# A change to a kernel

A Trainium2 kernel in Tile. Each change is traced through the code before it is run; then its result is given, and at the end why.

## The inputs

From the reference program:

~~~python
kernel_name = 'mk_conv_preact_d4_conv_nhwc64_595e38'
~~~

The reference program's inputs, by name, type and shape:

~~~text
x: float32 [4, 256, 64, 64]
L0_conv_w1a: float32 [256, 256]
L0_conv_b1a: float32 [256]
L0_conv_w2a: float32 [256, 256]
L0_conv_b2a: float32 [256]
L0_conv_w1b: float32 [256, 256]
L0_conv_b1b: float32 [256]
L0_conv_w2b: float32 [256, 256]
L0_conv_b2b: float32 [256]
L0_conv_qkv_w: float32 [768, 256]
L0_conv_qkv_b: float32 [768]
L0_conv_wo_w: float32 [256, 256]
L0_conv_wo_b: float32 [256]
L0_conv_lepe_w: float32 [256, 1, 3, 3]
L0_conv_lepe_b: float32 [256]
L1_conv_w1a: float32 [256, 256]
L1_conv_b1a: float32 [256]
L1_conv_w2a: float32 [256, 256]
L1_conv_b2a: float32 [256]
L1_conv_w1b: float32 [256, 256]
L1_conv_b1b: float32 [256]
L1_conv_w2b: float32 [256, 256]
L1_conv_b2b: float32 [256]
L1_conv_qkv_w: float32 [768, 256]
L1_conv_qkv_b: float32 [768]
L1_conv_wo_w: float32 [256, 256]
L1_conv_wo_b: float32 [256]
L1_conv_lepe_w: float32 [256, 1, 3, 3]
L1_conv_lepe_b: float32 [256]
L2_conv_pe: float32 [4096, 256]
L2_conv_order: int32 [4096]
L2_conv_norm_w: float32 [256]
L2_conv_norm_b: float32 [256]
L2_conv_in_proj_w: float32 [1024, 256]
L2_conv_conv_w: float32 [512, 4]
L2_conv_conv_b: float32 [512]
L2_conv_x_proj_w: float32 [48, 512]
L2_conv_dt_proj_w: float32 [512, 16]
L2_conv_dt_proj_b: float32 [512]
L2_conv_A_log: float32 [512, 16]
L2_conv_D: float32 [512]
L2_conv_out_proj_w: float32 [256, 512]
L3_conv_ln_g: float32 [256]
L3_conv_ln_b: float32 [256]
L3_conv_ln1_g: float32 [64]
L3_conv_ln1_b: float32 [64]
L3_conv_in_proj_w: float32 [64, 256]
L3_conv_conv_w: float32 [128, 4]
L3_conv_conv_b: float32 [128]
L3_conv_x_proj_w: float32 [128, 36]
L3_conv_dt_proj_w: float32 [4, 128]
L3_conv_dt_proj_b: float32 [128]
L3_conv_A_log: float32 [128, 16]
L3_conv_Dparam: float32 [128]
L3_conv_out_proj_w: float32 [128, 64]
L3_conv_skip_scale: float32 [1]
L3_conv_fc1_w: float32 [64, 256]
L3_conv_fc1_b: float32 [256]
L3_conv_fc2_w: float32 [256, 64]
L3_conv_fc2_b: float32 [64]
L3_conv_outc_w: float32 [256, 256]
L3_conv_bn_g: float32 [256]
L3_conv_bn_b: float32 [256]
L3_conv_bn_m: float32 [256]
L3_conv_bn_v: float32 [256]
~~~

## The kernel

This version passes the check below. Parts that the changes do not touch are left out, as marked.

~~~python
from contextlib import ExitStack
import concourse.bass as bass
import concourse.tile as tile
from concourse import mybir
from concourse.masks import make_identity
from concourse._compat import with_exitstack
F32 = mybir.dt.float32
BF16 = mybir.dt.bfloat16
U32 = mybir.dt.uint32
AF = mybir.ActivationFunctionType
ALU = mybir.AluOpType
AX = mybir.AxisListType
# ... lines 13 to 15 left out
P = 128
NB = 4
C = 256
S = 64
T = S * S
NW = 8
# ... lines 22 to 28 left out
B1A, B2A, B1B, B2B, BQ, BK, BV, BO, LEPE_B, LEPE_W = 0, 2, 4, 6, 8, 10, 12, 14, 16, 18
ATT_VEC = LEPE_W + 18
# ... lines 31 to 35 left out
class Net:
    def __init__(self, tc, ctx):
# ... lines 38 to 44 left out
        nc.vector.tensor_scalar(self.minus, self.ident, -1.0, None, ALU.mult)
# ... lines 46 to 48 left out
        nc.vector.memset(self.one_gn, 1.0 / (2 * S * C))
# ... lines 50 to 56 left out
        nc.vector.tensor_tensor(pick, self.ident[:, 0:DS], self.ident[:, 32 : 32 + DS], ALU.add)
        self.pick = const.tile([P, DS], BF16, name="pick")
        nc.vector.tensor_tensor(self.pick, pick, self.ident[:, 64 : 64 + DS], ALU.add)
        self.eps = const.tile([P, 1], F32, name="eps")
        nc.vector.memset(self.eps, 1e-5)
    def attention_layers(self, x, w_drams, v_drams):
        tc, nc = self.tc, self.nc
        with ExitStack() as ctx:
            wp = ctx.enter_context(tc.tile_pool(name="at_w", bufs=1))
            big = ctx.enter_context(tc.tile_pool(name="at_b", bufs=1))
            norm = ctx.enter_context(tc.tile_pool(name="at_n", bufs=2))
# ... lines 68 to 70 left out
            y = big.tile([P, 2, S, S], F32, name="att_y")
            ywin = big.tile([P, 2, NW, NW], F32, name="att_ywin")
            vimg = big.tile([P, 2, S + 10, S + 2], F32, name="vimg")
            nc.gpsimd.memset(vimg[:, :, :, 0 : S + 2 : S + 1], 0.0)
            nc.gpsimd.memset(vimg[:, :, S + 9 : S + 10, :], 0.0)
            qbuf = [
                [big.tile([P, 2, NW, 2, 64], F32, name=f"q{i}{m}") for m in range(2)]
                for i in range(2)
            ]
            for t in qbuf[0] + qbuf[1]:
                for r in range(0, P, 32):
                    nc.gpsimd.memset(t[r : r + 32, :, :, 1 - r // 32 % 2, :], 0.0)
            layers = []
            for i in range(2):
                vec = wp.tile([P, ATT_VEC], F32, name=f"att_v{i}")
                nc.sync.dma_start(vec, v_drams[i])
                half_b2b = wp.tile([P, 2], F32, name=f"half_b2b{i}")
                nc.vector.tensor_scalar(half_b2b, vec[:, B2B : B2B + 2], 0.5, None, ALU.mult)
                neg_bq = wp.tile([P, 2], F32, name=f"neg_bq{i}")
                nc.vector.tensor_scalar(neg_bq, vec[:, BQ : BQ + 2], -SCALE, None, ALU.mult)
                layers.append(dict(
                    vec=vec, half_b2b=half_b2b, neg_bq=neg_bq, xn={},
                    w=w_drams[i].rearrange("(k p) n -> p k n", p=P),
                ))
            def load_scan_weights(lay):
                lay["wa"] = wp.tile([P, 2, 4 * C], F32, tag="wa", name="att_wa")
                nc.sync.dma_start(lay["wa"], lay["w"][:, :, 0 : 4 * C])
            def load_attention_weights(lay):
                lay["wb"] = wp.tile([P, 2, 4 * C], F32, tag="wb", name="att_wb")
                nc.sync.dma_start(lay["wb"], lay["w"][:, :, 4 * C :])
            strip = [slice(s * 8, s * 8 + 8) for s in range(NW)]
            def gn(lay, s, psum):
                xs = x.rearrange("p (c h w) -> p c w h", c=2, w=S)[:, :, strip[s], :]
                box = {}
                def wide(t):
                    return t.rearrange("p (o w u) -> p o w u", o=1, u=1).to_broadcast([P, 2, 8, S])
                def columns(tag, part):
                    ps = psum().tile([P, NT], F32, tag="mm", name=f"gn_{tag}")
                    nc.tensor.matmul(
                        ps[:, 0:8], self.one_gn,
                        part.rearrange("p (g o) -> p g o", o=1).to_broadcast([P, 4, 2]),
                        start=True, stop=True,
                    )
                    return ps[:, 0:8]
                def sums():
                    box["s1"] = self.small.tile([P, 4], F32, tag="gn_s1", name="gn_s1")
                    xr = x.rearrange("p (n w) -> p n w", w=S)[:, :, strip[s]]
                    nc.vector.tensor_reduce(
                        box["s1"], xr.rearrange("p n (g t) -> p g n t", t=2), AX.XY, ALU.add
                    )
                def center():
                    pm = columns("pm", box["s1"])
                    mean = self.small.tile([P, 8], F32, tag="gn_mean", name="gn_mean")
                    nc.vector.tensor_copy(mean, pm)
                    lay["xn"][s] = xn = norm.tile([P, 2, 8, S], F32, tag="xn", name="att_xn")
                    nc.gpsimd.tensor_tensor(xn, xs, wide(mean), ALU.subtract)
                def square():
                    sq = norm.tile([P, 2, 8 * S], F32, tag="sq", name="gn_sq", bufs=1)
                    nc.scalar.activation(
                        sq, lay["xn"][s].rearrange("p c w h -> p c (w h)"), AF.Square
                    )
                    box["s2"] = self.small.tile([P, 4], F32, tag="gn_s2", name="gn_s2")
                    nc.vector.tensor_reduce(
                        box["s2"], sq.rearrange("p c (g n) -> p g c n", g=4), AX.XY, ALU.add
                    )
                def scale():
                    pv = columns("pv", box["s2"])
                    rstd = self.small.tile([P, 8], F32, tag="gn_rstd", name="gn_rstd")
                    nc.vector.tensor_scalar(rstd, pv, 1e-5, None, ALU.add)
                    nc.gpsimd.tensor_tensor(
                        rstd, rstd, self.minus_half.to_broadcast([P, 8]), ALU.pow
                    )
                    xn = lay["xn"][s]
                    nc.gpsimd.tensor_tensor(xn, xn, wide(rstd), ALU.mult)
                return sums, center, square, scale
            def conv(psum, w, w0, src, m):
                ps = psum.tile([P, NT], F32, tag="mm", name="conv_ps")
                for k in range(2):
                    nc.tensor.matmul(
                        ps, w[:, k, w0 + m * P : w0 + (m + 1) * P], src[:, k],
                        start=(k == 0), stop=(k == 1),
                    )
# ... lines 153 to 158 stand in the diff
                        out = acc = vimg[:, m, 8 * s : 8 * s + 8, 1 : S + 1]
                        if psum:
                            if kh == 0 and kw == 0:
                                box[m] = psum.tile([P, NT], F32, tag="lp", name="lp", bufs=1)
                            acc = box[m].rearrange("p (w h) -> p w h", h=S)
                            if kh < 2 or kw < 2:
                                out = acc
# ... lines 166 to 177 stand in the diff
                return [tap(m, kh, kw) for m in range(2) for kh in range(3) for kw in range(3)]
            kvd = dram.tile([NW * NW, 64, 2 * C], F32, name="kv_dram")
            kvd_w = kvd.rearrange("(a b) p f -> b p a f", b=NW)
            def queries(lay, s, m, psum):
                src = y[:, :, strip[s], :].rearrange("p c w h -> p c (w h)")
                ps = conv(psum, lay["wb"], WQ - 4 * C, src, m)
                q = qbuf[s % 2][m]
                def evict():
                    for h in range(NH):
                        rows = slice(h * 32, h * 32 + 32)
                        b, h2 = divmod(h, 2)
                        nc.scalar.activation(
                            q[rows, b, :, h2, :].rearrange("p w (j i) -> p w j i", i=8),
                            ps[rows].rearrange("p (j w i) -> p w j i", j=8, i=8),
                            AF.Identity, bias=lay["neg_bq"][rows, m : m + 1], scale=-SCALE,
                        )
                def double():
                    for b in range(2):
                        here, there = slice(b * 64, b * 64 + 64), slice(64 - b * 64, 128 - b * 64)
                        nc.sync.dma_start(q[there, b], q[here, b])
                return evict, double
            def scan_phase(lay, work, psum, tail):
                vec = lay["vec"]
                def hidden(name, w0, src, func, bias, scale=1.0):
                    t = work.tile([P, 2, NT], F32, tag=name, name=name, bufs=1)
                    def half(m):
                        ps = conv(psum, lay["wa"], w0, src, m)
                        nc.scalar.activation(t[:, m], ps, func, bias=bias[:, m : m + 1], scale=scale)
                    return t, half
                def scan(s, f, z):
                    nc.vector.tensor_scalar(f, f, 0.5, 0.5, ALU.mult, ALU.add)
                    nc.vector.scalar_tensor_tensor(z, f, 1.0, z, ALU.subtract, ALU.mult)
                    fr = f.rearrange("p c (w h) -> p c w h", h=S)
                    nc.gpsimd.memset(fr[:, 0, :, S - 1 : S], 0.0)
                    nc.gpsimd.memset(fr[:, 1, :, 0:1], 0.0)
                    ys = y[:, :, strip[s], :].rearrange("p c w h -> p c (w h)")
                    nc.vector.tensor_tensor_scan(
                        ys[:, 0, ::-1], f[:, 0, ::-1], z[:, 0, ::-1], 0.0, ALU.mult, ALU.subtract
                    )
                    nc.vector.tensor_tensor_scan(
                        ys[:, 1, :], f[:, 1, :], z[:, 1, :], 0.0, ALU.mult, ALU.subtract
                    )
                    for c in range(2):
                        nc.vector.tensor_reduce(
                            ywin[:, c, :, s],
                            y[:, c, strip[s], :].rearrange("p j (w i) -> p w j i", i=8),
                            AX.XY, ALU.add,
                        )
                def keys_values(s):
                    src = y[:, :, strip[s], :].rearrange("p c w h -> p c (w h)")
                    vst = work.tile([P, 2, NW, 64], F32, tag="vst", name="vst", bufs=1)
                    for m in range(2):
                        ps = conv(psum, lay["wb"], WV - 4 * C, src, m)
                        img = vimg[:, m, 9 + s * 8 : 17 + s * 8, 1 : S + 1]
                        nc.scalar.activation(
                            img, ps.rearrange("p (w h) -> p w h", h=S), AF.Identity,
                            bias=vec[:, BV + m : BV + m + 1],
                        )
                        nc.gpsimd.tensor_copy(
                            vst[:, m].rearrange("p w (j i) -> p w j i", i=8),
                            img.rearrange("p j (w i) -> p w j i", i=8),
                        )
                    kst = work.tile([P, NW, 2, 64], F32, tag="kst", name="kst", bufs=1)
                    for m in range(2):
                        ps = conv(psum, lay["wb"], WK - 4 * C, src, m)
                        nc.scalar.activation(
                            kst[:, :, m, :].rearrange("p w (j i) -> p w j i", i=8),
                            ps.rearrange("p (j w i) -> p w j i", j=8, i=8), AF.Identity,
                            bias=vec[:, BK + m : BK + m + 1],
                        )
                    for b in range(2):
                        nc.sync.dma_start(
                            kvd_w[s][:, :, b * P : (b + 1) * P],
                            kst[b * 64 : b * 64 + 64].rearrange("p a m t -> p a (m t)"),
                        )
                    vt = [
                        psum.tile([P, 2, C], F32, tag="vt", name="vt_ps", bufs=2) for i in range(2)
                    ]
                    for a in range(NW // 2):
                        for m in range(2):
                            nc.tensor.transpose(
                                vt[a // 2][:, a % 2, m * P : (m + 1) * P],
                                vst[:, m, 2 * a : 2 * a + 2, :].rearrange("p w t -> p (w t)"),
                                self.ident,
                            )
                    vn = work.tile([P, NW // 2, C], F32, tag="vn", name="vn", bufs=1)
                    nc.vector.tensor_copy(vn[:, 0:2], vt[0])
                    nc.scalar.activation(vn[:, 2:4], vt[1], AF.Copy)
                    vrow = kvd.rearrange("(a w b) t c -> b w t a c", w=2, b=NW)[s]
                    for w in range(2):
                        nc.sync.dma_start(vrow[w][:, :, C:], vn[w * 64 : w * 64 + 64])
                nc.gpsimd.memset(vimg[:, :, 8:9, :], 0.0)
                doubles = []
                for s in range(NW):
                    g = gn(lay, s + 2, lambda: psum) if s + 2 < NW else [lambda: None] * 4
                    taps = lepe(lay, s - 3, psum) if s >= 3 else []
                    g[0]()
                    xn = lay["xn"].pop(s).rearrange("p c w h -> p c (w h)")
                    ha, ha_half = hidden("ha", W1A, xn, AF.Tanh, vec[:, B1A : B1A + 2])
                    hb, hb_half = hidden("hb", W1B, xn, AF.Tanh, vec[:, B1B : B1B + 2])
                    z, z_half = hidden("z", W2A, ha, AF.Tanh, vec[:, B2A : B2A + 2])
                    f, f_half = hidden("f", W2B, hb, AF.Tanh, lay["half_b2b"], scale=0.5)
# ... lines 280 to 282 left out
                    for t in taps[:9]:
                        t()
                    if s == 0:
                        for t in tail:
                            t()
                        load_attention_weights(lay)
# ... lines 289 to 291 left out
                    for t in taps[9:]:
# ... lines 293 to 303 left out
                    doubles = [queries(lay, s - 5, m, psum) for m in range(2)] if s in (5, 6) else []
                    for evict, _ in doubles:
                        evict()
                keys_values(NW - 1)
            def routing(lay, work, psum):
                qk = []
                for w0, b0 in ((WQ, BQ), (WK, BK)):
                    m_t = work.tile([P, 2, 64], F32, tag="qkwin", name="qkwin", bufs=2)
                    for m in range(2):
                        ps = psum.tile([P, NT], F32, tag="mm", name="win_ps")
                        for k in range(2):
                            c0 = w0 - 4 * C + m * P
                            nc.tensor.matmul(
                                ps[:, 0:64], lay["wb"][:, k, c0 : c0 + P],
# ... lines 318 to 320 left out
                        nc.scalar.activation(
                            m_t[:, m, :], ps[:, 0:64], AF.Identity,
                            bias=lay["vec"][:, b0 + m : b0 + m + 1], scale=1.0 / 64,
                        )
                    qk.append(m_t)
# ... lines 326 to 338 left out
            def window_phase(lay, work, psum, idx, nxt):
                vec, wb = lay["vec"], lay["wb"]
                n_pair = NW * NW // 2
                regs, kv, pr, sm, ov = {}, {}, {}, {}, {}
                def window(i, w):
                    sj, a = divmod(i, 4)
                    return (2 * a + w) * NW + sj
                def indices(i):
                    if i < n_pair:
                        regs[i] = []
                        for w in range(2):
                            p = window(i, w)
                            loads, win = nc.values_load_multi_w_load_instructions(
                                idx[p : p + 1, 0:TOPK], engines=[ET.SP], min_val=0,
                                max_val=NW * NW - 1,
                                skip_runtime_bounds_check_because="places among 64 columns",
                            )
                            regs[i].append(win)
                def gather(i):
                    if i < n_pair:
                        for w, win in enumerate(regs.pop(i)):
                            kv[i, w] = t = work.tile([P, 2, 2 * C], F32, tag="kv", name="kv", bufs=6)
                            for j in range(TOPK):
                                r = (j % 2) * 64
                                nc.sync.dma_start(
                                    t[r : r + 64, j // 2],
                                    kvd[bass.ds(win[j], 1)].rearrange("o p f -> p (o f)"),
# ... lines 366 to 389 left out
                def exps(i, w, part=range(4)):
                    if i < n_pair:
                        if 0 in part:
                            sm[i, w] = self.small.tile([P, 4], F32, tag="sm", name="sm", bufs=4)
                            pr[i, w] = work.tile([P, 4, 2, 2, 64], F32, tag="pr", name="pr", bufs=2)
                        t = pr[i, w]
                        for cq in part:
                            nc.scalar.activation(
                                t[:, cq].rearrange("p j r t -> p r j t"),
                                sc[w][:, :, cq, :].rearrange("p r (j t) -> p r j t", j=2),
                                AF.Exp, bias=mn[w][:, cq : cq + 1], scale=-1.0,
                                accum_out=sm[i, w][:, cq : cq + 1],
                            )
                def normalise(i, w):
                    if i < n_pair:
                        t, s = pr[i, w], sm.pop((i, w))
                        nc.vector.reciprocal(s, s)
                        t = t.rearrange("p c j r t -> p c (j r t)")
                        nc.gpsimd.tensor_tensor(
                            t, t, s.rearrange("p (a o) -> p a o", o=1).to_broadcast([P, 4, 256]),
                            ALU.mult,
                        )
                pt, pts = {}, {}
                def turn(i, w):
                    pt[w] = [
                        psum.tile([P, 4, P], F32, tag="pt", name="pt_ps", bufs=2) for j in range(2)
                    ]
                    t = pr.pop((i, w))
                    for j in range(2):
                        for cq in range(4):
                            nc.tensor.transpose(
                                pt[w][j][:, cq, :], t[:, cq, j].rearrange("p r t -> p (r t)"),
                                self.ident,
                            )
                    pts[w] = [
                        work.tile([P, 4, P], F32, tag=f"pts{j}", name="pts", bufs=2)
                        for j in range(2)
                    ]
                def turned(w, j):
                    if j == 0:
                        nc.vector.tensor_copy(pts[w][0], pt[w][0])
                    else:
                        nc.scalar.activation(pts[w][1], pt[w][1], AF.Copy)
                def values(i, w):
                    if w == 0:
                        ov[i] = psum.tile([P, 2, 2, 8, 2, 8], F32, tag="ov", name="ov_ps", bufs=1)
                    t = kv.pop((i, w))
                    for m in range(2):
                        for j in range(2):
                            for b in range(2):
                                cq = 2 * m + b
                                c0 = C + cq * 64
                                nc.tensor.matmul(
                                    ov[i][b * 64 : b * 64 + 64, m, :, :, w, :],
                                    t[:, j, c0 : c0 + 64], pts[w][j][:, cq, :],
                                    start=(j == 0), stop=(j == 1),
                                )
                def own_rows(i):
                    if i >= 0:
                        sj, a = divmod(i, 4)
                        for r in range(4):
                            rows = slice(r * 32, r * 32 + 32)
                            out = vimg[rows, :, 8 * sj : 8 * sj + 8, 1 + a * 16 : 17 + a * 16]
                            nc.vector.tensor_tensor(
                                out, ov[i][rows, :, r % 2].rearrange("p m j w i -> p m j (w i)"),
                                out, ALU.add,
                            )
                        del ov[i]
                def project(s, m, psum):
                    src = vimg[:, :, 8 * s : 8 * s + 8, 1 : S + 1]
                    ps = conv(psum, wb, WO - 4 * C, src, m)
                    def add():
                        xs = x.rearrange("p (c h w) -> p c w h", c=2, w=S)[:, m, strip[s], :]
                        nc.vector.scalar_tensor_tensor(
                            xs, ps.rearrange("p (w h) -> p w h", h=S),
                            vec[:, BO + m : BO + m + 1], xs, ALU.add, ALU.add,
                        )
                    return add
                indices(0)
                gather(0)
                indices(1)
                gather(1)
                indices(2)
                scores(0)
                for w in range(2):
# ... lines 475 to 481 stand in the diff
                double = None
                for i in range(n_pair):
                    sj, a = divmod(i, 4)
                    add = evict = None
                    gather(i + 2)
                    if double:
                        double()
                        double = None
                    indices(i + 3)
                    scores(i + 1)
                    smallest(i + 1, 0)
                    turn(i, 0)
                    smallest(i + 1, 1)
                    exps(i + 1, 0, (0, 1))
                    turned(0, 0)
                    turned(0, 1)
                    exps(i + 1, 0, (2, 3))
                    own_rows(i - 1)
                    if a == 3 and sj + 2 < NW:
                        evict, double = queries(lay, sj + 2, 0, psum)
                    elif a == 0 and 1 < sj + 1 < NW:
                        evict, double = queries(lay, sj + 1, 1, psum)
                    elif a in (1, 2) and sj:
# ... lines 505 to 513 stand in the diff
                    if evict:
# ... lines 515 to 521 stand in the diff
                def tail(m):
                    def step():
                        if m == 0:
                            own_rows(n_pair - 1)
                        project(NW - 1, m, box["psum"])()
                    return step
                box = {}
                return box, [tail(0), tail(1)]
            load_scan_weights(layers[0])
            with tc.tile_pool(name="at_p0", bufs=2, space=PSUM, reuse_waits="tile") as psum:
                box = {"psum": psum}
                g = [gn(layers[0], s, lambda: box["psum"]) for s in range(2)]
                for step in (g[0][0], g[1][0], g[0][1], g[0][2], g[0][3], g[1][1], g[1][2]):
                    step()
            tail = g[1][3:]
            for i, lay in enumerate(layers):
                with tc.tile_pool(name=f"at_a{i}", bufs=1, reuse_waits="tile") as work, tc.tile_pool(
                    name=f"at_p{i}", bufs=5, space=PSUM, reuse_waits="tile"
                ) as psum:
# ... lines 541 to 548 stand in the diff
                    nxt = layers[i + 1] if i + 1 < len(layers) else None
                    box, tail = window_phase(lay, work, psum, idx, nxt)
                    if nxt is None:
                        box["psum"] = psum
                        for t in tail:
                            t()
    def col_stats(self, x, work, psum, tag="sq", bufs=2):
        nc = self.nc
        n_mm = 2 * T // NT
        pm = psum.tile([P, NT], F32, tag="mm", name="cs_pm")
        for k in range(n_mm):
            nc.tensor.matmul(
                pm, self.one_ln, x[:, k * NT : (k + 1) * NT], start=(k == 0), stop=(k == n_mm - 1)
            )
        mean = self.small.tile([P, 32], F32, tag="cs_m", name="cs_m")
        nc.vector.tensor_reduce(
            mean, pm.rearrange("p (n g t) -> p g n t", g=32, t=2), AX.XY, ALU.add
        )
        nc.vector.tensor_scalar(mean, mean, 1.0 / (2 * S), None, ALU.mult)
        neg = self.small.tile([P, 1], F32, tag="cs_a", name="cs_a")
        nc.vector.tensor_reduce(neg, mean, AX.X, ALU.add)
        nc.vector.tensor_scalar(neg, neg, -1.0 / 32, None, ALU.mult)
        pv = psum.tile([P, NT], F32, tag="mm", name="cs_pv")
        for k in range(0, n_mm, 2):
            sq = work.tile([P, 2, NT], F32, tag=tag, name="cs_sq", bufs=bufs)
            nc.scalar.activation(
                sq.rearrange("p a t -> p (a t)"), x[:, k * NT : (k + 2) * NT], AF.Square, bias=neg
            )
            for i in range(2):
                nc.tensor.matmul(
                    pv, self.one_ln, sq[:, i, :], start=(k + i == 0), stop=(k + i == n_mm - 1)
                )
        var = self.small.tile([P, 32], F32, tag="cs_v", name="cs_v")
        nc.vector.tensor_reduce(
            var, pv.rearrange("p (n g t) -> p g n t", g=32, t=2), AX.XY, ALU.add
        )
        dm = self.small.tile([P, 32], F32, tag="cs_d", name="cs_d")
        nc.vector.tensor_scalar(dm, mean, neg, None, ALU.add)
        nc.vector.tensor_tensor(dm, dm, dm, ALU.mult)
        nc.vector.scalar_tensor_tensor(var, var, 1.0 / (2 * S), dm, ALU.mult, ALU.subtract)
        return mean, var
    def scan_blocks(self, blocks, loop, psum, psb, psy):
        nc = self.nc
        slots = [(blk, n) for blk in blocks for n in range(DS)]
        halves = [slice(s, s + NT) for s in range(0, NC, NT)]
        pb, da, cb, h = {}, {}, {}, {}
        def load_c(i):
            if i < len(slots):
                blk, n = slots[i]
                cb[i] = loop.tile([P, NC], F32, tag="cb", name="cb", bufs=4)
                nc.sync.dma_start(cb[i], blk["cd"][n].partition_broadcast(P))
        def spread(i):
            if i < len(slots):
                blk, n = slots[i]
                pb[i] = psb.tile([P, NC], F32, tag="pb", name="pb")
                for ss in halves:
                    nc.tensor.matmul(
                        pb[i][:, ss], self.pick[:, n : n + 1].to_broadcast([P, P]),
                        blk["parts"][:, ss], start=True, stop=True,
                    )
        def decay(i):
            if i < len(slots):
                blk, n = slots[i]
                da[i] = loop.tile([P, NC], F32, tag="da", name="da", bufs=4)
                nc.scalar.activation(da[i], blk["delta"], AF.Exp, scale=blk["a"](n))
        def keep(i):
            if i >= 0 and not slots[i][0]["last"]:
                blk, n = slots[i]
                nc.scalar.activation(blk["state"](n), h[i][:, NC - 1 : NC], AF.Copy)
        def finish(blk, step):
            if step == 0:
                for ss in halves:
                    nc.scalar.activation(blk["du"][:, ss], blk["y"][:, ss], AF.Copy)
            if step in (1, 2):
                ss = halves[step - 1]
                blk["out"] = ps = psum.tile([P, NT], F32, tag="mm", name="fin_ps")
                for i in range(NT // P):
                    t = slice(ss.start + i * P, ss.start + i * P + P)
                    nc.tensor.matmul(
                        ps[:, i * P : (i + 1) * P], blk["du"][:, t], self.ident,
# ... lines 629 to 631 left out
        def gate(blk, half):
            ss = halves[half]
            nc.vector.tensor_tensor(blk["zs"][:, ss], blk["out"], blk["zs"][:, ss], ALU.mult)
# ... lines 635 to 640 left out
        for i, (blk, n) in enumerate(slots):
            nc.vector.tensor_tensor(pb[i], blk["du"], pb[i], ALU.mult)
            h[i] = loop.tile([P, NC], F32, tag="h", name="h", bufs=3)
            nc.vector.tensor_tensor_scan(
                h[i], da[i], pb[i], 0.0 if blk["first"] else blk["state"](n), ALU.mult, ALU.add
            )
            hc = loop.tile([P, NC], F32, tag="hc", name="hc", bufs=2)
            nc.gpsimd.tensor_tensor(hc, h[i], cb[i], ALU.mult)
# ... lines 649 to 658 left out
            for step in blk["bg"].get(n, ()):
                step()
# ... lines 661 to 669 left out
        for step in range(4):
            if step >= 2:
                gate(blocks[-1], step - 2)
            finish(blocks[-1], step)
    def exp_ln_tables(self):
        self.nc.scalar.preload_act_table_set("natural_log_exp_and_others")
    def rsqrt(self, out, v, bias):
        self.nc.scalar.activation(out, v, AF.Ln, bias=bias)
        self.nc.scalar.activation(out, out, AF.Exp, scale=-0.5)
    def eps_row(self, wp, var):
        row = wp.tile([P, 32, 2], F32, name="eps_row")
        self.nc.vector.tensor_scalar(
            row, var.rearrange("p (g o) -> p g o", o=1).to_broadcast([P, 32, 2]),
            1e-5, 2e-5, ALU.add, ALU.mult,
        )
        return row.rearrange("p (o g) t -> p o (g t)", o=1).to_broadcast([P, NT // S, S])
    def norm_steps(self, src, dst, erow, gain, shift, work, psum, keep=True):
        nc = self.nc
        box = {}
# ... lines 689 to 692 left out
        def center():
# ... lines 694 to 698 left out
            box["sq"] = sq = (
                work.tile([P, 2, NT], F32, tag="sq", name="ln_sq") if keep else src()
            )
            nc.scalar.activation(sq, dst, AF.Square)
        def deviation():
            pv = psum.tile([P, NT], F32, tag="mm", name="ln_pv")
            for c in range(2):
                nc.tensor.matmul(pv, self.one_ln, box["sq"][:, c, :], start=(c == 0), stop=False)
# ... lines 707 to 709 left out
        def scale():
            nc.gpsimd.tensor_tensor(
                dst, dst, box["rs"].rearrange("p (o t) -> p o t", o=1).to_broadcast([P, 2, NT]),
                ALU.mult,
            )
        def affine():
            for c in range(2):
                nc.scalar.activation(
                    dst[:, c, :], dst[:, c, :], AF.Identity, bias=shift[:, c : c + 1],
# ... lines 719 to 726 left out
    def scan_consts(self, wp, al, d):
# ... lines 728 to 731 left out
        nc.vector.tensor_scalar(a_neg, a_neg, -1.0, None, ALU.mult)
        diag_d = wp.tile([P, nb, P], F32, name="diag_d")
        for b in range(nb):
            nc.vector.tensor_scalar(diag_d[:, b], self.ident, d[:, b : b + 1], None, ALU.mult)
        return a_neg, diag_d
    def delta_steps(self, blk, wdt, dtb, work, psum):
        nc = self.nc
        def proj(s):
# ... lines 740 to 744 left out
            nc.scalar.activation(blk["du"][:, s : s + NT], ps, AF.Identity, bias=dtb)
            if s:
# ... lines 747 to 749 left out
                nc.scalar.activation(e, e, AF.Ln, bias=1.0)
        def add():
            nc.vector.scalar_tensor_tensor(
                blk["delta"], blk["du"], 0.0, blk["delta"], ALU.max, ALU.add
            )
        def times_u():
            nc.gpsimd.tensor_tensor(blk["du"], blk["delta"], blk["u"], ALU.mult)
        return lambda: proj(0), lambda: proj(NT), add, times_u
# ... lines 758 to 769 left out
    def fold_taps(self, wxi, win, cw, loop, n):
        nc = self.nc
        cwb = loop.tile([P, NC], F32, tag="cb", name="cwb", bufs=4)
        for j in range(4):
            nc.sync.dma_start(cwb[:, j % 2 * n : j % 2 * n + n], cw[j].partition_broadcast(P))
            for k in range(2):
                nc.vector.tensor_tensor(
                    wxi[:, k, j, :], win[:, k, 0:n], cwb[:, j % 2 * n : j % 2 * n + n], ALU.mult
                )
    def mamba_layer(self, x, pe_dram, w_in, w_cw, w_x, w_dt, w_out, v_dram):
        tc, nc = self.tc, self.nc
        ND = 4
        with ExitStack() as ctx:
            wp = ctx.enter_context(tc.tile_pool(name="m2_w", bufs=1))
            work = ctx.enter_context(tc.tile_pool(name="m2_a", bufs=2))
            loop = ctx.enter_context(tc.tile_pool(name="m2_b", bufs=2))
# ... lines 786 to 791 left out
            vec = wp.tile([P, M2_VEC], F32, name="m2_v")
            nc.sync.dma_start(vec, v_dram)
# ... lines 794 to 801 left out
            win = loop.tile([P, 2, NT], F32, tag="cb", name="m2_win", bufs=4)
            nc.sync.dma_start(win, w_in.rearrange("(k p) n -> p k n", p=P)[:, :, 0 : ND * P])
            wxi = wp.tile([P, 2, 4, ND * P], F32, name="m2_wxi")
            self.fold_taps(wxi, win, w_cw, loop, ND * P)
            dtb = vec[:, M2_DTB : M2_DTB + ND]
            a_neg, diag_d = self.scan_consts(
                wp, vec[:, M2_AL : M2_AL + ND * DS], vec[:, M2_D : M2_D + ND]
# ... lines 809 to 813 left out
            self.nc.scalar.activation(
                dev, var.rearrange("p (g o) -> p g o", o=1).to_broadcast([P, 32, 2]), AF.Ln,
                bias=self.eps,
            )
            nc.scalar.activation(dev, dev, AF.Exp, scale=0.5)
            wide = dev.rearrange("p (o g) t -> p o (g t)", o=1).to_broadcast([P, NT // S, S])
# ... lines 820 to 822 left out
            for k in range(n_chunk):
                for d in range(ND):
                    chunks[k]["blocks"].append(dict(
                        a=lambda n, d=d: a_neg[:, d, n : n + 1],
                        state=lambda n, d=d: state[:, d, n : n + 1],
                        diag_d=diag_d[:, d], first=(k == 0), last=(k == n_chunk - 1), bg={},
# ... lines 829 to 832 left out
            def norm(k, s, tag="pe", bufs=1):
# ... lines 834 to 838 left out
                def position():
                    pe = box["pe"].rearrange("p c (h w) -> p c h w", w=S)
                    for c in range(2):
                        nc.gpsimd.tensor_tensor(pe[:, c], pe[:, c], wide, ALU.mult)
                def add():
                    xs = x.rearrange("p (c t) -> p c t", c=2)[:, :, t0 : t0 + NT]
                    nc.gpsimd.tensor_tensor(box["pe"], box["pe"], xs, ALU.add)
                dst = chunks[k]["xn"][:, :, 3 + s * NT : 3 + s * NT + NT]
                return (load, position, add) + self.norm_steps(
                    lambda: box["pe"], dst, erow, vec[:, M2_NW : M2_NW + 2],
                    vec[:, M2_NB : M2_NB + 2], work, psum, keep=False,
                )
            def in_u(k, d, s, i):
                def step():
# ... lines 853 to 865 left out
                    if i == 3:
                        nc.scalar.activation(
                            chunk["u"][d][:, s * NT : s * NT + NT], chunk["ps"], AF.Identity,
                            bias=vec[:, M2_CB + d : M2_CB + d + 1],
                        )
                return step
# ... lines 872 to 875 left out
            def in_z(k, d, s):
                def step():
# ... lines 878 to 888 left out
                return step
            def silu(*what):
                def step():
# ... lines 892 to 895 left out
                return step
            def x_proj(k, s):
# ... lines 898 to 903 left out
                def step():
                    first = chunks[k]["blocks"][0]
# ... lines 906 to 911 left out
                    self.table(first["bct"], first["parts"], s, psum, project)
                    if s == 1:
                        nc.sync.dma_start(first["cd"], first["bct"][DS : 2 * DS, :])
                return step
# ... lines 916 to 920 left out
            def out_proj(k, s, m):
# ... lines 922 to 931 left out
                def add():
                    t0 = m * T + k * NC + s * NT
                    nc.vector.tensor_tensor(
                        x[:, t0 : t0 + NT], box["ps"], x[:, t0 : t0 + NT], ALU.add
                    )
                return lambda: proj(0), lambda: proj(1), add
            begin(0)
            halves = [norm(0, 0), norm(0, 1, "zs", 5)]
# ... lines 940 to 947 left out
            for k in range(n_chunk):
                more = k + 1 < n_chunk
                bg = [blk["bg"] for blk in chunks[k]["blocks"]]
                def put(d, where, steps):
                    for i, f in zip(where, steps):
                        bg[d].setdefault(i, []).append(f)
# ... lines 954 to 965 left out
                if more:
                    put(0, (0,), (lambda k=k: begin(k + 1),))
                    put(0, (0, 0, 2, 5, 6, 8, 10, 11), self.later(lambda k=k: norm(k + 1, 0), 8))
                    h1 = self.later(lambda k=k: norm(k + 1, 1), 8)
# ... lines 970 to 987 left out
    def later(self, make, n):
        box = []
        def step(i):
# ... lines 991 to 995 left out
        return [step(i) for i in range(n)]
    def grouped_mamba_layer(self, x, ws_dram, outc_dram, v_dram, out_b):
        tc, nc = self.tc, self.nc
        w_in, w_cw, w_x, w_dt, w_out, w_f1, w_f2 = ws_dram
        with ExitStack() as ctx:
            wp = ctx.enter_context(tc.tile_pool(name="m3_w", bufs=1))
            work = ctx.enter_context(tc.tile_pool(name="m3_a", bufs=2))
            loop = ctx.enter_context(tc.tile_pool(name="m3_b", bufs=2))
# ... lines 1004 to 1009 left out
            vec = wp.tile([P, M3_VEC], F32, name="m3_v")
            nc.sync.dma_start(vec, v_dram)
            wz = wp.tile([P, 2, P], F32, name="m3_wz")
            win = loop.tile([P, 2, P], F32, tag="cb", name="m3_win", bufs=4)
# ... lines 1014 to 1016 left out
            for t in (win, wz, wf1, wout, wf2):
                nc.gpsimd.memset(t, 0.0)
            for g in range(2):
                r = slice(g * 64, g * 64 + 64)
                nc.sync.dma_start(win[r, g, :], w_in[:, 0:P])
# ... lines 1022 to 1032 left out
            self.fold_taps(wxi, win, w_cw, loop, P)
            dtb = vec[:, M3_DTB : M3_DTB + 1]
            a_neg, diag_d = self.scan_consts(
                wp, vec[:, M3_AL : M3_AL + DS], vec[:, M3_D : M3_D + 1]
            )
            skip = wp.tile([P, P], F32, name="m3_skip")
            nc.vector.tensor_scalar(skip, self.ident, vec[:, M3_SK : M3_SK + 1], None, ALU.mult)
            for g in range(2):
                r = slice(g * 64, g * 64 + 64)
                wm = self.small.tile([P, 1], F32, tag="wm", name="wm")
                nc.vector.tensor_reduce(wm, wout[:, g, r], AX.X, ALU.add)
                nc.vector.tensor_scalar(wm, wm, -1.0 / 64, None, ALU.mult)
                nc.vector.tensor_scalar(wout[:, g, r], wout[:, g, r], wm, None, ALU.add)
            f1b = wp.tile([P, 2], F32, name="m3_f1b")
            pf = psum.tile([P, NT], F32, tag="mm", name="pf")
            for f in range(2):
                nc.tensor.matmul(
                    pf[:, f : f + 1], wf1[:, 0, f * P : (f + 1) * P],
                    vec[:, M3_L1B : M3_L1B + 1], start=True, stop=True,
                )
            nc.vector.tensor_tensor(f1b, pf[:, 0:2], vec[:, M3_F1B : M3_F1B + 2], ALU.add)
            for g in range(2):
                nc.vector.tensor_scalar(
                    wf1[:, g], wf1[:, g], vec[:, M3_L1G : M3_L1G + 1], None, ALU.mult
                )
            bns = wp.tile([P, 2], F32, name="m3_bns")
            self.rsqrt(bns, vec[:, M3_BV : M3_BV + 2], self.eps)
            nc.vector.tensor_tensor(bns, bns, vec[:, M3_BG : M3_BG + 2], ALU.mult)
            bnb = wp.tile([P, 2], F32, name="m3_bnb")
            nc.vector.tensor_tensor(bnb, bns, vec[:, M3_BM : M3_BM + 2], ALU.mult)
            nc.vector.tensor_tensor(bnb, vec[:, M3_BB : M3_BB + 2], bnb, ALU.subtract)
# ... lines 1064 to 1068 left out
            for k in range(n_chunk):
                for q in range(4):
                    chunks[k]["blocks"].append(dict(
                        a=lambda n: a_neg[:, 0, n : n + 1],
                        state=lambda n, q=q: state[:, q, n : n + 1],
                        diag_d=diag_d[:, 0], first=(k == 0), last=(k == n_chunk - 1), bg={},
# ... lines 1075 to 1078 left out
            def norm(k, s):
# ... lines 1080 to 1082 left out
                return self.norm_steps(
                    lambda: xs, dst, erow, vec[:, M3_LG : M3_LG + 2], vec[:, M3_LB : M3_LB + 2],
                    work, psum,
                )
            def prep(k, q, also):
# ... lines 1088 to 1091 left out
                def in_u(s, i):
# ... lines 1093 to 1101 left out
                    if i == 1:
                        nc.scalar.activation(
                            blk["u"][:, s * NT : s * NT + NT], box["ps"], AF.Identity,
                            bias=vec[:, M3_CB : M3_CB + 1],
# ... lines 1106 to 1128 left out
            def in_z(k, q):
                def step():
# ... lines 1131 to 1140 left out
                return step
# ... lines 1142 to 1144 left out
            def mlp(k, c, s):
                ss = slice(s * NT, s * NT + NT)
                box = {}
                def out_proj():
# ... lines 1149 to 1154 left out
                    box["sq"] = sq = work.tile([P, 2, NT], F32, tag="sq", name="m_sq")
                    nc.scalar.activation(sq[:, 0, :], ps, AF.Square)
                    nc.scalar.activation(sq[:, 1, :], ps, AF.Copy)
                def deviation():
                    pv = psum.tile([P, NT], F32, tag="mm", name="m_pv")
                    nc.tensor.matmul(pv, self.one_half, box["sq"][:, 0, :], start=True, stop=True)
                    box["rs"] = rs = work.tile([P, NT], F32, tag="rs", name="m_rs")
                    self.rsqrt(rs, pv, self.eps)
                def scale():
                    box["m2"] = m2 = box["sq"][:, 1, :]
                    nc.gpsimd.tensor_tensor(m2, m2, box["rs"], ALU.mult)
                def fc1():
                    box["hid"] = hid = work.tile([P, 4, NT], F32, tag="hid", name="hid", bufs=1)
                    for i in range(4):
# ... lines 1169 to 1173 left out
                        nc.scalar.activation(hid[:, i, :], ps, AF.Gelu, bias=f1b[:, f : f + 1])
                    self.exp_ln_tables()
                def fc2(first):
                    if first:
# ... lines 1178 to 1184 left out
                    for i in (0, 1) if first else (2, 3):
# ... lines 1186 to 1190 left out
                    if not first:
                        nc.scalar.activation(
                            chunks[k]["xo", c][:, ss], box["ps"], AF.Identity,
                            bias=vec[:, M3_F2B : M3_F2B + 1],
                        )
                return out_proj, deviation, scale, fc1, lambda: fc2(True), lambda: fc2(False)
            def out_conv(k, s):
                chunks[k]["yo", s] = []
                for m in range(2):
# ... lines 1200 to 1206 left out
                    nc.scalar.activation(
                        yo, ps, AF.Identity, bias=bnb[:, m : m + 1], scale=bns[:, m : m + 1]
                    )
                    chunks[k]["yo", s].append(yo)
# ... lines 1211 to 1214 left out
            def out(k, s, m):
                def step():
# ... lines 1217 to 1219 left out
                    nc.gpsimd.tensor_tensor(yo, xs, yo, ALU.add)
                    nc.sync.dma_start(out_b[m * P : (m + 1) * P, t0 : t0 + NT], yo)
                return step
            begin(0)
            halves = [norm(0, 0), norm(0, 1)]
# ... lines 1225 to 1229 left out
            for k in range(n_chunk):
                more = k + 1 < n_chunk
                blocks = chunks[k]["blocks"]
                def put(q, where, steps):
                    for i, f in zip(where, steps):
                        blocks[q]["bg"].setdefault(i, []).append(f)
                for q in range(4):
                    put(q, (0,), (in_z(k, q),))
                    also = [lambda k=k, q=q: silu_z(k, q)]
                    if q == 2 and k:
                        also.append(lambda k=k: out_silu(k - 1))
# ... lines 1241 to 1258 left out
                if more:
                    put(2, (0,), (lambda k=k: begin(k + 1),))
                    put(2, (1, 2, 5, 7, 8), self.later(lambda k=k: norm(k + 1, 0), 5))
                    put(2, (7, 8, 11, 14, 15), self.later(lambda k=k: norm(k + 1, 1), 5))
# ... lines 1263 to 1341 left out
def kernel(**inputs):
# ... lines 1343 to 1357 left out
    return r.results[0]["out_0_dram"].reshape(NB, C, S, S)
~~~

## The check

Each version is built for the chip and then run in the instruction-level simulator with its race detector on. The run must end, and the outputs must be finite and agree with the reference within bounds. A version can fail by a data race, a semaphore race, a deadlock, NaN or inf, wrong values, a read of memory that it has not written, or a refusal by the build. The simulator fills memory that was never written with NaN and refuses most reads of bytes that still belong to an earlier tile. Tile gives a tile its slot at its first write; tiles of one tag take their slots in the order in which the code first writes them, while other ready work may be reordered; a deadlock over slots is found when the kernel is built.

## Change 1, to the kernel above

~~~diff
--- before.py
+++ after.py
@@ -153,6 +153,7 @@
                 return ps
             def lepe(lay, s, psum=None):
                 vec = lay["vec"]
+                eng = nc.vector if psum else nc.gpsimd
                 box = {}
                 def tap(m, kh, kw):
                     def step():
@@ -166,12 +167,12 @@
                         win = vimg[:, m, 8 * s + 8 + kw : 8 * s + 16 + kw, kh : kh + S]
                         i = LEPE_W + m * 9 + kh * 3 + kw
                         if kh == 0 and kw == 0:
-                            nc.vector.tensor_scalar(
+                            eng.tensor_scalar(
                                 out, win, vec[:, i : i + 1],
                                 vec[:, LEPE_B + m : LEPE_B + m + 1], ALU.mult, ALU.add,
                             )
                         else:
-                            nc.vector.scalar_tensor_tensor(
+                            eng.scalar_tensor_tensor(
                                 out, win, vec[:, i : i + 1], acc, ALU.mult, ALU.add
                             )
                     return step
@@ -475,7 +476,7 @@
                     smallest(0, w)
                     exps(0, w)
                     normalise(0, w)
-                taps = lepe(lay, NW - 2) + lepe(lay, NW - 1)
+                taps = [t for s in range(NW - 3, NW) for t in lepe(lay, s)]
                 if nxt:
                     load_scan_weights(nxt)
                     head = [g for s in range(2) for g in gn(nxt, s, lambda: psum)]
@@ -505,9 +506,10 @@
                         add = project(sj - 1, a - 1, psum)
                     normalise(i + 1, 0)
                     turn(i, 1)
-                    exps(i + 1, 1)
+                    exps(i + 1, 1, (0, 1))
                     turned(1, 0)
                     turned(1, 1)
+                    exps(i + 1, 1, (2, 3))
                     if add:
                         add()
                     normalise(i + 1, 1)
@@ -515,7 +517,7 @@
                         evict()
                     values(i, 0)
                     values(i, 1)
-                    for t in taps[4 * i // 3 : 4 * (i + 1) // 3]:
+                    for t in taps[2 * i : 2 * i + 2]:
                         t()
                     if nxt and i >= n_pair - 8:
                         head[i - n_pair + 8]()
@@ -541,8 +543,6 @@
                     box["psum"] = psum
                     scan_phase(lay, work, psum, tail)
                     idx = routing(lay, work, psum)
-                    for t in lepe(lay, NW - 3, psum):
-                        t()
                 with tc.tile_pool(name=f"at_c{i}", bufs=1, reuse_waits="tile") as work, tc.tile_pool(
                     name=f"at_q{i}", bufs=1, space=PSUM, reuse_waits="tile"
                 ) as psum:
~~~

### Trace

1. The diff, hunk by hunk:
 - `eng = nc.vector if psum else nc.gpsimd` is a new local in `lepe`.
 - The two instructions in `tap` are issued on `eng`; operands are `vimg` and `vec`, plus PSUM tag "lp" when `psum` is given.
 - `taps` in `window_phase` grows from two strips (6, 7) to three (5, 6, 7).
 - `exps(i + 1, 1)` is split into parts (0, 1) and (2, 3), around `turned(1, 0)` and `turned(1, 1)`; it touches `sc`, `mn`, `sm`, `pr`.
 - The slice of taps per trip becomes `2 * i : 2 * i + 2`.
 - The `lepe(lay, NW - 3, psum)` loop after `routing` goes, and with it one use of tag "lp" per output half.

2. Which calls get GpSimd? `scan_phase` has `lepe(lay, s - 3, psum) if s >= 3`, which passes a pool and stays on VectorE. `window_phase` calls `lepe(lay, s)`, so `psum` is None. The existing `if psum:` already tests the same object. On the None path `out = acc = vimg[...]` and `box[m]` is never made, so no GpSimd instruction has a PSUM operand. The Trainium skill's PSUM page rules out GpSimd there, and `vimg`, `vec` are `big` and `wp` tiles in SBUF. That rule is kept by the `if psum` branch.

3. Operand shapes on GpSimd. `out` is [128, 8, 64] from `vimg[:, m, 8 * s : 8 * s + 8, 1 : S + 1]`. `win` has rows 8s+8+kw to 8s+16+kw and columns kh to kh+64, the same shape. The scalars are [128, 1] columns of `vec`, all fp32. Everything starts at partition 0 with 128 partitions, so partitions match; GpSimd core k works on its own 16 partitions, and tap after tap stays within a core.

4. Is `scalar_tensor_tensor` accepted on GpSimd, and `tensor_scalar` with two pointer scalars? The printed code uses GpSimd only for `memset`, `tensor_copy` and `tensor_tensor`. The Trainium skill does not say whether this three-operand form is allowed there. No printed line decides it; it stays the main uncertainty.

5. Names. The comprehension `[t for s in range(NW - 3, NW) for t in lepe(lay, s)]` uses `lay`, a parameter of `window_phase`, and the outer `lepe`. Its `s` and `t` are local to the comprehension. Each `lepe` call has its own `eng`, `vec` and `box`, so no late binding is shared between strips.

6. Count of taps. Each `lepe` returns 2 × 3 × 3 = 18, so 54 in all. Trip i = 0 runs 0 and 1, i = 13 runs 26 and 27, i = 26 runs 52 and 53, and i = 27 to 31 run empty slices. All 54 run once. Formerly 36 taps ended at i = 26 too, since 4·27//3 = 36.

7. Does a strip overwrite image rows that an earlier strip still reads? Image strip s sits at rows 9+8s to 16+8s. Taps of strip s read rows 8s+8 to 8s+17 and write rows 8s to 8s+7.
 Strip 5 reads 48 to 57 and writes 40 to 47. Strip 4, done at s = 7 of the scan phase, reads 40 to 49: it precedes strip 5 in trace order. Strip 6 writes 48 to 55, which strip 5 reads, and comes after it, at taps 18 to 35. Strip 7 writes 56 to 63 and reads 64 to 73; row 73 is `S + 9`, zeroed at the start, and the height is 74.
 Per half m the order is also kept. Tile records the read-before-write dependencies, now between VectorE and GpSimd for strip 4 to strip 5.

8. Does strip 5 have its first write before `acc` is read? Its first tap (kh = kw = 0) writes `out` by `tensor_scalar` with the bias, with no `acc` read. Later taps read the same bytes of `vimg`. The removed loop accumulated in "lp" and put only the last tap into `vimg`; the sum is the same nine terms and bias in fp32, in the same order.

9. Are the lepe results there before `own_rows` adds onto them? `own_rows(i - 1)` for strip 5 runs first with pair 20, at trip 21; strip 5's taps end at trip 8 (tap 17). Strip 6 begins with pair 24 at trip 25; its last tap 35 is at trip 17. Strip 7 begins with pair 28 at trip 29; tap 53 is at trip 26.
 `own_rows` of early strips touches rows below 40, away from all of these. `project(sj - 1, ...)` reads strip sj - 1 after its four `own_rows`; strip 5 is read at sj = 6, a = 1, trip 25, right after `own_rows(24)`; pair 23's was at trip 24. The last strip goes through `tail`.

10. Removed loop: what else depended on it? It produced strip 5 in `vimg` only, which step 9 shows is now made in time. In the scan pool, "lp" has `bufs=1` and is still allocated by strips 0 to 4 in order; two fewer allocations free nothing that others wait on, so no new cycle arises there.

11. Split `exps`. With part (0, 1), `0 in part` allocates `sm` and `pr`; part (2, 3) finds `pr[i, w]` and `sm[i, w]` under the same key. `normalise(i + 1, 1)`, which pops `sm`, follows both. The first write of `pr[i+1, 1]` still follows `turn(i, 1)`, which popped and read `pr[i, 1]`; with `bufs=2` the slot needed is that of (i, 1), released by the transposes of `turn(i, 1)`.
 The ScalarE copy `turned(1, 1)` now sits before the last two exps and needs only `pt[1][1]`, made by those transposes. It waits on no later exp, so ScalarE is not blocked in a cycle. The w = 0 path has this exact pattern. At i = 31, `i + 1 < n_pair` is false and both calls do nothing.

12. GpSimd's queue. Each trip now adds two taps beside the two `normalise` multiplies, and in the last eight trips the gn steps. A tap depends on `vimg` and `vec` only, and no tap waits on a tile slot. SWDGE descriptors are not at stake, since the printed DMAs are on `nc.sync`. VectorE reading the shared port costs time, not order.

13. Next layer: `keys_values(0)` of the second layer writes rows 9 to 16, and `project` of the tail reads 56 to 63 before `keys_values(6)`; taps end at trip 26 in trace order, and the tracked accesses order them. No bytes are left unordered.

14. Weighing. Rows, counts, slots and orders close. The riskiest new access is strip 5's in-place write to rows 40 to 47 on GpSimd after VectorE's strip 4 reads, closed by the trace order in step 7. What stays open is the legality of the two GpSimd instructions (step 4); a refusal at build would come first of all. On the printed lines the forecast is a pass, with that refusal as a serious alternative.

Verdict before the run: it passes the check (chance of passing: 54 in 100).

### Result

The version was refused by the build.

~~~text
ValueError: I-1346: Engine Pool is invalid for TensorScalarPtr instruction. Must be DVE. A scalar_tensor_tensor runs only on the Vector engine (DVE), and the compiler refuses the program. Use nc.vector.scalar_tensor_tensor
  line 1288, in net_kernel: net.attention_layers(
  line 550, in attention_layers: box, tail = window_phase(lay, work, psum, idx, nxt)
  line 521, in window_phase: t()
  line 175, in step: eng.scalar_tensor_tensor(
~~~

## Trying a fix

Step 4 left this question open: message I-1346 answers it for `eng.scalar_tensor_tensor(` at line 175, where `eng` is `nc.gpsimd` and only the Vector engine is valid. A repair must multiply and add in two GpSimd instructions, with scratch for the product; the idle `sq` slot of `norm` adds no space.

~~~diff
--- before.py
+++ after.py
@@ -172,8 +172,13 @@
                                 vec[:, LEPE_B + m : LEPE_B + m + 1], ALU.mult, ALU.add,
                             )
-                        else:
-                            eng.scalar_tensor_tensor(
+                        elif psum:
+                            nc.vector.scalar_tensor_tensor(
                                 out, win, vec[:, i : i + 1], acc, ALU.mult, ALU.add
                             )
+                        else:
+                            prod = norm.tile([P, 2, 8 * S], F32, tag="sq", name="lepe_prod", bufs=1)
+                            prod = prod[:, 0].rearrange("p (w h) -> p w h", h=S)
+                            eng.tensor_scalar(prod, win, vec[:, i : i + 1], None, ALU.mult)
+                            eng.tensor_tensor(out, prod, acc, ALU.add)
                     return step
                 return [tap(m, kh, kw) for m in range(2) for kh in range(3) for kw in range(3)]
~~~

The refused instruction no longer reaches GpSimd. The first tap's `tensor_scalar` was traced before the refusal, and `tensor_tensor` is used there already. Each product is written and read within one tap, and `square` also finishes with `sq` inside its step, so `bufs=1` should not deadlock. The rounding of the product is small. The remaining risk is a later refusal of `tensor_scalar` or a fault in the moved strip 5 that the refusal hid. Chance of passing: 84 in 100.

The patched version passed the check.

The run confirms that the build accepts the split form and that the three-strip list passes the check; the patched version was not run on a chip. It cures the fault and keeps every window tap on GpSimd, giving up the fused tap. "Idle" is false: `head` reaches `square` at trip 26, beside taps 52 and 53. "Must" is too strong: leaving that instruction on `nc.vector` was another mend, with less of the change kept.

## Why change 1 failed

The message supplies the deciding rule: `scalar_tensor_tensor` belongs to the Vector engine. Before the change the instruction stood as `nc.vector.scalar_tensor_tensor` on both paths of `lepe`, and that fixed engine protected it. The first tap of each half issues `tensor_scalar`, which the build takes on GpSimd, so the refusal came only at the second tap of trip 0.

On a chip. The build refuses this version, so no program exists and nothing reaches a chip.

The trace in hindsight. Step 4 stood at the right instruction and left it open: "No printed line decides it". Step 14 then forecast a pass with that question unanswered. Step 4 also put the two forms together, though only `scalar_tensor_tensor` is refused; `tensor_scalar` with two pointer scalars stays on GpSimd in the patched version.

The printed code gave a hint, though not one that told the two forms apart. Every `scalar_tensor_tensor` that it shows before the change, among them those in `scan`, `project`, `col_stats` and `delta_steps`, is on `nc.vector`, while its GpSimd arithmetic is all `tensor_tensor`. A new engine and instruction pairing with no precedent should have weighed more than 54 for a pass allowed.

Step 12's "Each trip now adds two taps" is loose: step 6 itself shows that trips 27 to 31 run none. Its "no tap waits on a tile slot" ceases to hold in the patched version, where the product takes the `sq` slot. Step 11's "needs only `pt[1][1]`" leaves out the slot of `pts[1][1]`, which `values(i - 1, 1)` frees earlier in the code, so its conclusion stands. The recounts of 54 taps, trips 8, 17 and 26, and the `vimg` rows agree with the code.

To carry over. When a change swaps the engine behind a variable such as `eng`, check each instruction form issued through it separately on the new engine: here `scalar_tensor_tensor` must stay on the Vector engine, while GpSimd took `tensor_scalar` and `tensor_tensor`.
